# Rescheduling the expert-weight preparation (square, norm, scale, high and low halves) around the router and token-sorting phase on TensorE, ScalarE and VectorE

A Trainium2 kernel in raw Bass, reviewed for correctness before it was run.

## The reference

~~~python
import numpy as np
import jax
import jax.numpy as jnp
def _softmax(x, axis=-1):
    return jax.nn.softmax(x, axis=axis)
def _gelu(x):
    return jax.nn.gelu(x, approximate=True)
def _silu(x):
    return jax.nn.silu(x)
def _sigmoid(x):
    return jax.nn.sigmoid(x)
def _layernorm(x, axis=-1, eps=1e-05):
    m = jnp.mean(x, axis=axis, keepdims=True)
    v = jnp.var(x, axis=axis, keepdims=True)
    return (x - m) / jnp.sqrt(v + eps)
def _scatter_add(tgt, idx, src, axis=0):
    return tgt.at[idx].add(src)
def _segment_sum(src, seg, n):
    return jax.ops.segment_sum(src, seg, n)
kernel_name = 'mk_adaln_d1_jaxref_r8_571bf2'
def setup_inputs(seed: int=0):
    np.random.seed(seed)
    _w = jnp.asarray
    def _L0_attn_setup():
        import jax, jax.numpy as jnp
        import numpy as np
        ROPE_THETA = 10000.0
        def rope(t, rot_dim):
            S = t.shape[-2]
            half = rot_dim // 2
            inv_freq = 1.0 / ROPE_THETA ** (jnp.arange(0, rot_dim, 2, dtype=jnp.float32) / rot_dim)
            freqs = jnp.arange(S, dtype=jnp.float32)[:, None] * inv_freq[None, :]
            freqs = jnp.repeat(freqs, 2, axis=-1)
            cos, sin = (jnp.cos(freqs), jnp.sin(freqs))
            t_rot, t_pass = (t[..., :rot_dim], t[..., rot_dim:])
            x = t_rot.reshape(*t_rot.shape[:-1], half, 2)
            rh = jnp.stack([-x[..., 1], x[..., 0]], axis=-1).reshape(t_rot.shape)
            t_rot = t_rot * cos + rh * sin
            return jnp.concatenate([t_rot, t_pass], axis=-1)
        def feature_map(x):
            norm = jnp.sqrt(jnp.sum(x * x, axis=-1, keepdims=True))
            return x / jnp.maximum(norm, 1e-12)
        key = jax.random.key(seed)
        kx, kwi, kwo = jax.random.split(key, 3)
        B, S, D = (8, 512, 256)
        scale = 0.02
        return {'X': jax.random.normal(kx, (B, S, D), dtype=jnp.float32), 'W_in': jax.random.normal(kwi, (3 * D, D), dtype=jnp.float32) * scale, 'b_in': jnp.zeros((3 * D,), dtype=jnp.float32), 'W_out': jax.random.normal(kwo, (D, D), dtype=jnp.float32) * scale, 'b_out': jnp.zeros((D,), dtype=jnp.float32)}
    _L0_attn_in = _L0_attn_setup()
    def _L0_ffn_setup():
        import jax, jax.numpy as jnp
        import numpy as np
        E = 8
        H = 256
        F = 704
        TOPK = 2
        key = jax.random.key(seed)
        ks = jax.random.split(key, 5)
        std = 0.02
        x = jax.random.normal(ks[0], (4, 256, H), dtype=jnp.float32)
        router_w = jax.random.normal(ks[1], (E, H), dtype=jnp.float32) * std
        Wg = jax.random.normal(ks[2], (E, F, H), dtype=jnp.float32) * std
        Wu = jax.random.normal(ks[3], (E, F, H), dtype=jnp.float32) * std
        Wd = jax.random.normal(ks[4], (E, H, F), dtype=jnp.float32) * std
        return {'x': x, 'router_w': router_w, 'Wg': Wg, 'Wu': Wu, 'Wd': Wd}
    _L0_ffn_in = _L0_ffn_setup()
    _L0_c = _w((lambda *s: np.random.randn(*s).astype(np.float32) * 0.05)(4, 256))
    _L0_wmod = _w((lambda *s: np.random.randn(*s).astype(np.float32) * 0.05)(256, 6 * 256) * 256 ** (-0.5))
    _d = {'L0_attn_X': _L0_attn_in['X'], 'L0_attn_W_in': _L0_attn_in['W_in'], 'L0_attn_b_in': _L0_attn_in['b_in'], 'L0_attn_W_out': _L0_attn_in['W_out'], 'L0_attn_b_out': _L0_attn_in['b_out'], 'L0_ffn_router_w': _L0_ffn_in['router_w'], 'L0_ffn_Wg': _L0_ffn_in['Wg'], 'L0_ffn_Wu': _L0_ffn_in['Wu'], 'L0_ffn_Wd': _L0_ffn_in['Wd'], 'L0_c': _L0_c, 'L0_wmod': _L0_wmod}
    _x0 = _d['L0_attn_X']
    _d['L0_attn_X'] = jax.random.normal(jax.random.fold_in(jax.random.key(seed), 1), (4, 256, 256), dtype=_x0.dtype)
    del _x0
    return _d
def reference(L0_attn_X, L0_attn_W_in, L0_attn_b_in, L0_attn_W_out, L0_attn_b_out, L0_ffn_router_w, L0_ffn_Wg, L0_ffn_Wu, L0_ffn_Wd, L0_c, L0_wmod):
    def _L0_attn_ref(X, W_in, b_in, W_out, b_out):
        import jax, jax.numpy as jnp
        import numpy as np
        ROPE_THETA = 10000.0
        def rope(t, rot_dim):
            S = t.shape[-2]
            half = rot_dim // 2
            inv_freq = 1.0 / ROPE_THETA ** (jnp.arange(0, rot_dim, 2, dtype=jnp.float32) / rot_dim)
            freqs = jnp.arange(S, dtype=jnp.float32)[:, None] * inv_freq[None, :]
            freqs = jnp.repeat(freqs, 2, axis=-1)
            cos, sin = (jnp.cos(freqs), jnp.sin(freqs))
            t_rot, t_pass = (t[..., :rot_dim], t[..., rot_dim:])
            x = t_rot.reshape(*t_rot.shape[:-1], half, 2)
            rh = jnp.stack([-x[..., 1], x[..., 0]], axis=-1).reshape(t_rot.shape)
            t_rot = t_rot * cos + rh * sin
            return jnp.concatenate([t_rot, t_pass], axis=-1)
        def feature_map(x):
            norm = jnp.sqrt(jnp.sum(x * x, axis=-1, keepdims=True))
            return x / jnp.maximum(norm, 1e-12)
        D = X.shape[-1]
        QKV = jnp.einsum('bsd,ed->bse', X, W_in) + b_in
        Q, K, V = jnp.split(QKV, 3, axis=-1)
        rot_dim = D // 2
        Q = rope(Q, rot_dim)
        K = rope(K, rot_dim)
        A = jnp.sum(feature_map(K) * V, axis=-2)
        Y = A[:, None, :] * Q
        Y = jnp.einsum('bsd,ed->bse', Y, W_out) + b_out
        return Y + X
    def _L0_ffn_ref(x, router_w, Wg, Wu, Wd):
        import jax, jax.numpy as jnp
        import numpy as np
        E = 8
        H = 256
        F = 704
        TOPK = 2
        orig_shape = x.shape
        xt = x.reshape(-1, orig_shape[-1])
        logits = xt @ router_w.T
        probs = jax.nn.softmax(logits, axis=-1)
        topk_w, topk_idx = jax.lax.top_k(probs, TOPK)
        topk_w = topk_w / jnp.sum(topk_w, axis=-1, keepdims=True)
        onehot = jax.nn.one_hot(topk_idx, E, dtype=topk_w.dtype)
        comb = jnp.einsum('tk,tke->te', topk_w, onehot)
        out = jnp.zeros_like(xt)
        for e in range(E):
            gate = jax.nn.silu(xt @ Wg[e].T)
            up = xt @ Wu[e].T
            out = out + gate * up @ Wd[e].T * comb[:, e:e + 1]
        return out.reshape(orig_shape)
    x = L0_attn_X
    mod = (_silu(L0_c) @ L0_wmod).reshape(L0_c.shape[0], 6, 1, -1)
    sa, ca, ga, sb, cb, gb = (mod[:, 0], mod[:, 1], mod[:, 2], mod[:, 3], mod[:, 4], mod[:, 5])
    ga = (2 * (ga >= 0) - 1) * jnp.maximum(jnp.abs(ga), 0.25)
    gb = (2 * (gb >= 0) - 1) * jnp.maximum(jnp.abs(gb), 0.25)
    h = _layernorm(x, axis=-1) * (1 + ca) + sa
    x = x + ga * _L0_attn_ref(h, L0_attn_W_in, L0_attn_b_in, L0_attn_W_out, L0_attn_b_out)
    h = _layernorm(x, axis=-1) * (1 + cb) + sb
    x = x + gb * _L0_ffn_ref(h, L0_ffn_router_w, L0_ffn_Wg, L0_ffn_Wu, L0_ffn_Wd)
    return x
_drawn_inputs = setup_inputs
def setup_inputs(seed=0):
    import zlib
    import numpy as np
    out = dict(_drawn_inputs(seed))
    spreads = {'L0_attn_b_in': (0.0, 0.66), 'L0_attn_b_out': (0.0, 0.348)}
    factors = {'L0_attn_W_in': 3.551,
     'L0_attn_W_out': 3.371,
     'L0_ffn_router_w': 8.0,
     'L0_ffn_Wg': 8.0,
     'L0_ffn_Wu': 8.0,
     'L0_ffn_Wd': 8.0}
    for name, (base, spread) in spreads.items():
        noise = np.random.default_rng([zlib.crc32(name.encode()), seed]).standard_normal(out[name].shape)
        drawn = base * np.exp(spread * noise) if base else spread * noise
        out[name] = jnp.asarray(drawn.astype(out[name].dtype))
    for name, factor in factors.items():
        out[name] = (out[name] * factor).astype(out[name].dtype)
    return out
~~~

## The kernel before

This version passed the check below.

Parts that the change does not touch are left out, as marked.

~~~python
from contextlib import ExitStack
import numpy as np
import concourse.bass as bass
from concourse import mybir
ALU = mybir.AluOpType
ACT = mybir.ActivationFunctionType
AX = mybir.AxisListType
F32 = mybir.dt.float32
U32 = mybir.dt.uint32
I32 = mybir.dt.int32
F16 = mybir.dt.float16
BF16 = mybir.dt.bfloat16
P = 128
B, S, D = 4, 256, 256
E, F = 8, 704
TOKENS = B * S
TT = TOKENS // P
TB = S // P
DC = D // P
FC = (F + P - 1) // P
LAST_FROM = F - P
SLOT_TILES = (2 * TOKENS + E * (P - 1)) // P
NT = 24
UNSCALE, UNSCALE_UP, BACK = D, D + 1, D + 2
ROW = D + 4
GATE = ROW
ROW_ALL = ROW + D
PIECE = 256
PIECES = [min(PIECE, F - PIECE * n) for n in range((F + PIECE - 1) // PIECE)]
# ... lines 30 to 32 left out
UNIT_COLS = max(W1_MAT, W2_EXP)
FOLD = F // 2
MODS = 6
SHIFT_A, SCALE_A, GATE_A, SHIFT_B, SCALE_B, GATE_B = range(MODS)
ROWS_OF = [GATE_A, SHIFT_B, SCALE_B, GATE_B]
STAGED = 5
LEAST = 1e-30
EPS = 1e-5
TINY = 1e-24
GATE_MIN = 0.25
ROW_NORM = 2.0 ** 14
ACT_NORM = 2.0 ** 13
WEIGHT_UP = 2.0 ** 14
UNROLL = 4
TURNS = (SLOT_TILES - 1) // UNROLL
PEELED_LAST = range(1 + TURNS * UNROLL, SLOT_TILES)
PAIRS = 2 * TT
PLACES = 4
C_ID, C_TRI, C_ONE = 0, P, 2 * P
C_PART = 3 * P
C_REV = 4 * P
C_STEP = C_REV + E
C_TILE = C_STEP + 8
C_TOKEN = C_TILE + NT + 1
C_LOW = C_TOKEN + PAIRS
C_COLS = C_LOW + P
S_BQ, S_BSWAP = 0, 2
S_ROUTER = 3
S_COLS = S_ROUTER + DC * E
W1_OF, W2_OF = 0, 1
PREPARED = [(0, W1_OF), (1, W1_OF), (0, W2_OF), (2, W1_OF), (1, W2_OF), (3, W1_OF), (2, W2_OF), (4, W1_OF),
            (3, W2_OF), (5, W1_OF), (4, W2_OF), (6, W1_OF), (5, W2_OF), (7, W1_OF), (6, W2_OF), (7, W2_OF)]
UNITS = [(e, m) for e, of in PREPARED for m in ((0, 1) if of == W1_OF else (2,))]
NTH = {prep: n for n, prep in enumerate(PREPARED)}
UNIT = {unit: n for n, unit in enumerate(UNITS)}
# ... lines 68 to 103 left out
def layer(nc, X, W_in, b_kv, b_out, W_out, small_d, w1_d, w2_d, cond, wmod,
          keep_d, rot_feature_d, rot_token_d, out):
    ctx = ExitStack()
    with ctx:
        def sb(name, cols, dt=F32, parts=P):
            return ctx.enter_context(nc.sbuf_tensor(name, [parts, cols], dt))
        def sem(name):
            return ctx.enter_context(nc.semaphore(name))
        rows_d = nc.dram_tensor("token_rows", (TOKENS, ROW_ALL), F32, kind="Internal").ap()
        modrow_d = nc.dram_tensor("mod_rows", (B, 4 * D), F32, kind="Internal").ap()
        bank = [ctx.enter_context(nc.psum_tensor(f"bank{i}", [P, 512], F32)) for i in range(8)]
# ... lines 115 to 204 left out
        NR = TT * E
# ... lines 206 to 251 left out
        def units_of(e, of):
            return [(e, 0), (e, 1)] if of == W1_OF else [(e, 2)]
        def scale_of(e, m):
            c = 4 * e + (3 if m == 2 else 1)
# ... lines 256 to 298 left out
        TILE_SQUARES = {0: [(5, 0)], 1: [(4, 2)], 2: [(6, 1)], 3: [(5, 2)], 4: [(7, 1)], 5: [(6, 2)], 6: [(7, 2)]}
        TILE_SQUARES_END = {0: [(5, 1)], 1: [(6, 0)], 3: [(7, 0)]}
        TILE_NORM = {0: [(3, W2_OF)], 1: [(5, W1_OF)], 2: [(4, W2_OF)], 3: [(6, W1_OF)], 4: [(5, W2_OF)], 5: [(7, W1_OF)],
                     6: [(6, W2_OF)], 7: [(7, W2_OF)]}
        TILE_HIGH = {0: [(3, 2)], 1: [(5, 0)], 2: [(4, 2)], 3: [(6, 0)], 4: [(5, 2)], 5: [(7, 0)], 6: [(6, 2)]}
        TILE_HIGH_END = {1: [(5, 1)], 3: [(6, 1)], 5: [(7, 1)], 7: [(7, 2)]}
        TILE_LOW = {0: [(4, 0)], 1: [(3, 2)], 2: [(5, 1)], 3: [(4, 2)], 4: [(6, 1)], 5: [(5, 2)], 6: [(7, 1)]}
        TILE_LOW_END = {0: [(4, 1)], 1: [(5, 0)], 3: [(6, 0)], 5: [(7, 0)], 6: [(6, 2)], 7: [(7, 2)]}
# ... lines 307 to 375 left out
        def _(pe):
            def norm(e, of):
                n = NTH[e, of]
                pe.wait_ge(s["sumsq_ok"], UNIT[units_of(e, of)[-1]] + 1)
                if n:
                    pe.wait_ge(s["wscale_ok"], n)
                else:
                    pe.wait_ge(s["ones_ok"], 1)
                if of == W1_OF:
                    parts = W1_b16[:, 2 * e * W1_EXP:2 * e * W1_EXP + W1_EXP].rearrange("p (x f) -> p x f", f=FOLD)
                    count = W1_EXP // FOLD
# ... lines 387 to 478 left out
                                          xn2[b][:, t * D + dc * P:t * D + (dc + 1) * P], keep[:, C_ID:C_ID + P])
                mm.then_inc(s["th_done"], 1)
            def router(b):
                pe.wait_ge(s["h2T_ok"], DC * (b + 1))
                if b == 0:
                    pe.wait_ge(s["hT_ok"], DC * B)
                for t in range(TB):
                    for dc in range(DC):
                        mm = pe.matmul(logits_p[:, (b * TB + t) * E:(b * TB + t + 1) * E],
                                       h2T[:, dc * S + t * P:dc * S + (t + 1) * P],
                                       small[:, S_ROUTER + dc * E:S_ROUTER + (dc + 1) * E], start=(dc == 0), stop=(dc == DC - 1))
                mm.then_inc(s["r_done"], 1)
            pe.wait_ge(s["cond_ok"], 1)
            pe.wait_ge(wmod_in[0], 16)
            mod_columns((SHIFT_A, SCALE_A), s["modA_done"])
            pe.wait_ge(s["const_in"], 16)
            turn_x(0)
            pe.wait_ge(s["win_in"], 16)
            keys_values(0, 0)
            pe.wait_ge(wmod_in[1], 16)
            pe.wait_ge(wmod_in[2], 16)
            pe.wait_ge(s["modA_ok"], 2)
            mod_columns((GATE_A, SHIFT_B, SCALE_B, GATE_B), s["modB_done"])
            keys_values(0, 1)
            turn_x(1)
            pe.wait_ge(s["modB_ok"], 1)
            mod_rows()
            queries(0)
            keys_values(1, 0)
            keys_values(1, 1)
            attention_sum(0)
            y_of_h(0)
            turn_x(2)
            y_of_q(0)
            queries(1)
            keys_values(2, 0)
            keys_values(2, 1)
            norm(0, W1_OF)
            attention_sum(1)
            y_of_h(1)
            y_of_q(1)
            turn_x(3)
            turn_x2(0)
            norm(1, W1_OF)
            queries(2)
            keys_values(3, 0)
            keys_values(3, 1)
            norm(0, W2_OF)
            router(0)
            turn_x2(1)
            attention_sum(2)
            y_of_h(2)
            y_of_q(2)
            queries(3)
            router(1)
            attention_sum(3)
            y_of_h(3)
            y_of_q(3)
            norm(2, W1_OF)
            turn_x2(2)
            norm(1, W2_OF)
            router(2)
            turn_x2(3)
            router(3)
            norm(3, W1_OF)
            pe.wait_ge(s["sel_ok"], 1)
            pe.matmul(rank_p, keep[:, C_TRI:C_TRI + P], tiles_sum[0][:, SUM0:SUM0 + NR], start=True, stop=False)
            pe.wait_ge(s["sums_ok"], 1)
            pe.matmul(rank_p, keep[:, C_PART:C_PART + P], tiles_sum[3][:, SUM0 - E:SUM0 - E + NR], start=False, stop=True)
            pe.matmul(count_p, keep[:, C_PART:C_PART + P], tiles_sum[3][:, SUM0 + NR - E:SUM0 + NR],
                      start=True, stop=True).then_inc(s["cnt_done"], 1)
            norm(2, W2_OF)
            pe.wait_ge(s["tokens_ok"], 1)
            for i in range(PAIRS):
                pe.wait_ge(s["place_ok"], i // PLACES + 1)
                mm = pe.matmul(table_p, one_hot_place[:, i * P:(i + 1) * P], token_tile[:, i * (NT + 1):(i + 1) * (NT + 1)],
                               start=(i == 0), stop=(i == PAIRS - 1))
            mm.then_inc(s["table_done"], 1)
            norm(4, W1_OF)
            pe.wait_ge(s["wt_ok"], 1)
            for i in range(PAIRS):
                mm = pe.matmul(weights_p, one_hot_place[:, i * P:(i + 1) * P], weight_tile[:, i * 2 * NT:(i + 1) * 2 * NT],
                               start=(i == 0), stop=(i == PAIRS - 1))
            mm.then_inc(s["wt_done"], 1)
            def turn_slots(i, c):
                pe.wait_ge(xs_in[c % 4], 16 * (i + c // 4) + 16)
                if not (isinstance(i, int) and 4 * i + c < 1):
                    pe.wait_ge(s["slot_ok"], 4 * i + c)
                else:
                    pe.wait_ge(s["ident_ok"], 1)
                rows16 = xs[c % 4][:, 0:D].bitcast(F16)
                for k in range(4):
                    mm = pe.transpose(slots_p[:, k * P:(k + 1) * P], rows16[:, k * P:(k + 1) * P], ident16[:])
                mm.then_inc(s["xt_done"], 1)
            def gate_up(i, c):
                e = pe.value_load(tile_ei[0:1, bass.ds(4 * i + c, 1)], min_val=0, max_val=E - 1)
                pe.wait_ge(s["slot_ok"], 4 * i + c + 1)
                terms = [(half, kc, part) for kc in range(DC) for half, part in ((slot_hi, 0), (slot_hi, 1), (slot_lo, 0))]
                for n, w in enumerate(PIECES):
                    for k, (half, kc, part) in enumerate(terms):
                        mm = pe.matmul(bank[2 + n][:, 0:2 * w], half[:, kc * P:(kc + 1) * P],
                                       W1_pairs[:, bass.ds(e * 2 + part, 1), :, kc, n * PIECE:n * PIECE + w],
                                       start=(k == 0), stop=(k == len(terms) - 1))
                    mm.then_inc(s["gu_done"], 1)
            def turn_act(i, c):
                pe.wait_ge(s["act_ok"], len(PIECES) * (4 * i + c + 1))
                for fc in range(FC):
                    at = min(fc * P, LAST_FROM)
                    bk, col = (bank[5], fc * P) if fc < 4 else (bank[6], (fc - 4) * P)
                    mm = pe.transpose(bk[:, col:col + P], act[:, at:at + P], keep[:, C_ID:C_ID + P])
                    if fc == 3:
                        mm.then_inc(s["at_done"], 1)
                mm.then_inc(s["at_done"], 1)
            def down(i, c):
                e = pe.value_load(tile_ei[0:1, bass.ds(4 * i + c, 1)], min_val=0, max_val=E - 1)
                if isinstance(i, int) and i == 0 and c < E:
                    pe.wait_ge(s["lo_ok"], max(UNIT[k, 2] for k in range(c + 1)) + 1)
                pe.wait_ge(s["act_lo_ok"], 2 * (4 * i + c + 1))
                if not (isinstance(i, int) and 4 * i + c < 1):
                    pe.wait_ge(s["y_ok"], 4 * i + c)
                terms = [(a, fc, part) for a, part in ((act_hi, 0), (act_hi, 1), (act_lo, 0)) for fc in range(FC)]
                for k, (a, fc, part) in enumerate(terms):
                    mm = pe.matmul(bank[7][:, 0:D], a[:, fc * P:(fc + 1) * P],
                                   W2_16[:, bass.ds(e * 2 * W2_EXP + part * W2_EXP + fc * D, D)],
                                   start=(k == 0), stop=(k == len(terms) - 1))
                mm.then_inc(s["down_done"], 1)
            turn_slots(0, 0)
            pe.wait_ge(s["tile_ok"], 1)
            def tile_step(i, c):
                if isinstance(i, int) and i == 0 and c < E:
                    pe.wait_ge(s["lo_ok"], max(UNIT[k, 1] for k in range(c + 1)) + 1)
                gate_up(i, c)
                if not last(i, c):
                    turn_slots(i, c + 1)
                if c >= 1:
                    down(i, c - 1)
                for prep in at_tile(TILE_NORM, i, c):
                    norm(*prep)
                turn_act(i, c)
            turns(pe, tile_step)
            down(0, SLOT_TILES - 1)
        @block.scalar
        def _(sc):
# ... lines 622 to 628 left out
            sc.activation(ident16[:], keep[:, C_ID:C_ID + P], ACT.Copy).then_inc(s["ident_ok"], 1)
            def squares(e, m):
                n = UNIT[e, m]
                if m != 1:
# ... lines 633 to 639 left out
                ins.then_inc(s["sumsq_ok"], 1)
            def high(e, m):
                n = UNIT[e, m]
                sc.wait_ge(s["wscale_ok"], NTH[e, W2_OF if m == 2 else W1_OF] + 1)
                sc.activation(unit_out(W1_16, W2_16, e, m, 0), staged[n % STAGED][:, 0:unit_cols(m)], ACT.Identity,
                              scale=scale_of(e, m)).then_inc(s["hi_ok"], 1)
# ... lines 646 to 680 left out
                for dc in range(DC):
                    sc.activation(h2T[:, dc * S:(dc + 1) * S], bank[1][:, dc * S:(dc + 1) * S], ACT.Identity,
                                  scale=modcol(SCALE_B, dc, b), bias=modcol(SHIFT_B, dc, b)).then_inc(s["h2T_ok"], 1)
            def row_norms(b):
                sc.wait_ge(s["hrow_ok"], b + 1)
                for t in range(TB):
                    j = b * TB + t
                    if j >= 2:
                        sc.wait_ge(s["nsq_ok"], j - 1)
                    sc.activation(sink2[j % 2][:], xn2[b][:, t * D:(t + 1) * D], ACT.Square,
                                  accum_out=row_sq[:, j:j + 1]).then_inc(s["nsq_ok"], 1)
            def row_high(b):
                sc.wait_ge(s["rowscale_ok"], b + 1)
                if b >= 2:
                    sc.wait_ge(rows_out[b % 2], 16)
                for t in range(TB):
                    j = b * TB + t
                    sc.activation(row_at(b, t)[:, 0:D // 2].bitcast(F16), xn2[b][:, t * D:(t + 1) * D], ACT.Identity,
                                  scale=row_scale[:, j:j + 1]).then_inc(s["row_hi_ok"], 1)
            def spread_rows(n):
                sc.wait_ge(s["rowsT_done"], 1)
                sc.activation(modrow[:, n * 2 * D:(n + 1) * 2 * D], bank[7 if n == 0 else 1][0:B, :], ACT.Copy).then_inc(s["modrow_ok"], 1)
            sc.wait_ge(s["modA_ok"], 2)
            modulated(0)
            key_squares(0, 0)
            key_squares(0, 1)
            modulated(1)
            spread_rows(0)
            spread_rows(1)
            query_pass(0)
            key_squares(1, 0)
            key_squares(1, 1)
            squares(0, 0)
            weighted_out(0)
            modulated(2)
            squares(0, 1)
            query_pass(1)
            squares(1, 0)
            key_squares(2, 0)
            key_squares(2, 1)
            squares(1, 1)
            weighted_out(1)
            modulated(3)
            high(0, 0)
            high(0, 1)
            modulated2(0)
            query_pass(2)
            squares(0, 2)
            key_squares(3, 0)
            key_squares(3, 1)
            high(1, 0)
            high(1, 1)
            row_norms(0)
            modulated2(1)
            weighted_out(2)
            high(0, 2)
            query_pass(3)
            row_high(0)
            squares(2, 0)
            squares(2, 1)
            weighted_out(3)
            row_norms(1)
            row_high(1)
            squares(1, 2)
            high(2, 0)
            modulated2(2)
            high(2, 1)
            high(1, 2)
            row_norms(2)
            modulated2(3)
            squares(3, 0)
            row_high(2)
            squares(3, 1)
            row_norms(3)
            row_high(3)
            sc.wait_ge(s["sub_ok"], 1)
            sc.activation(expo, logit_less_max, ACT.Exp).then_inc(s["expo_ok"], 1)
            squares(2, 2)
            high(3, 0)
            high(3, 1)
            squares(4, 0)
            squares(4, 1)
            high(2, 2)
            high(4, 0)
            def slots_out(i, c):
                sc.wait_ge(s["xt_done"], 4 * i + c + 1)
                sc.activation(slot16, slots_p, ACT.Copy).then_inc(s["slot_ok"], 1)
            def tile_step(i, c):
                sc.wait_ge(s["unscale_ok"], 4 * i + c + 1)
                for n, w in enumerate(PIECES):
                    sc.wait_ge(s["gu_done"], len(PIECES) * (4 * i + c) + n + 1)
                    sc.activation(sig[:, n * PIECE:n * PIECE + w], bank[2 + n][:, 0:w], ACT.Silu,
                                  scale=unscale[c % 2][:, 0:1]).then_inc(s["sig_ok"], 1)
                if not last(i, c):
                    slots_out(i, c + 1)
                for unit in at_tile(TILE_SQUARES, i, c):
                    squares(*unit)
                for unit in at_tile(TILE_HIGH, i, c):
                    high(*unit)
                sc.wait_ge(s["at_done"], 2 * (4 * i + c) + 1)
                sc.activation(act_hi[:, 0:4 * P], bank[5][:], ACT.Copy).then_inc(s["act_hi_ok"], 1)
                sc.wait_ge(s["at_done"], 2 * (4 * i + c) + 2)
                sc.activation(act_hi[:, 4 * P:6 * P], bank[6][:, 0:2 * P], ACT.Copy).then_inc(s["act_hi_ok"], 1)
                for unit in at_tile(TILE_HIGH_END, i, c):
                    high(*unit)
                for unit in at_tile(TILE_SQUARES_END, i, c):
                    squares(*unit)
            slots_out(0, 0)
            high(4, 1)
            squares(3, 2)
            turns(sc, tile_step)
        def bc_mid(ap, n):
            return ap.rearrange("p (a m) -> p a m", a=1).to_broadcast([P, n, ap.shape[1]])
        def bc_last(ap, n):
            return ap.rearrange("p (m a) -> p m a", a=1).to_broadcast([P, ap.shape[1], n])
        @block.vector
        def _(ve):
            links = [0]
            def link(ins):
                links[0] += 1
                ins.then_inc(s["dchain"], 1)
                ve.wait_ge(s["dchain"], links[0])
            def power_scale(e, of):
                ve.wait_ge(s["norm_done"], NTH[e, of] + 1)
                unscale_col, scale_col = 4 * e + 2 * of, 4 * e + 2 * of + 1
                if of == W1_OF:
                    link(ve.tensor_reduce(norm_sq[:], bank[0][:, 0:FOLD], AX.X, ALU.max))
                    bits = norm_sq[:].bitcast(I32)
                else:
                    bits = bank[0][:, 384:385].bitcast(I32)
                link(ve.tensor_scalar(w_power[:], bits, 2.0 ** -24, None, ALU.mult))
                ve.tensor_scalar(w_scale_bits[:, scale_col:scale_col + 1], w_power[:], -2.0 ** 23, 204.0 * 2 ** 23,
                                 ALU.mult, ALU.add).then_inc(s["wscale_ok"], 1)
                link(ve.tensor_scalar(w_scale_bits[:, unscale_col:unscale_col + 1], w_power[:], 2.0 ** 23, 50.0 * 2 ** 23,
                                      ALU.mult, ALU.add))
                if of == W2_OF:
                    u1, u2 = w_scale[:, 4 * e:4 * e + 1], w_scale[:, unscale_col:unscale_col + 1]
                    link(ve.scalar_tensor_tensor(u2, u2, u1, u1, ALU.mult, ALU.mult))
            def low(e, m):
                n = UNIT[e, m]
                ve.wait_ge(s["hi_ok"], n + 1)
# ... lines 822 to 884 left out
                                        ALU.add, ALU.mult).then_inc(s["q0_ok"], 1)
            def residual(b):
                if b == 0:
                    ve.wait_ge(s["ga_in"], 16 * B)
                ve.wait_ge(s["y_done"], b + 1)
                ve.tensor_tensor(v3(xn2[b][:], TB), v3(bank[7][:], TB), bc_mid(of_batch(ga_b, b), TB),
                                 ALU.mult).then_inc(s["gated_ok"], 1)
                ve.wait_ge(s["gated_ok"], b + 1)
                xb = of_batch(x, b)
                ve.tensor_tensor(xb, xn2[b][:], xb, ALU.add).then_inc(s["x2_ok"], 1)
                ve.wait_ge(s["x2_ok"], b + 1)
                norm_stats(b, stats2, mean_var2, var_eps2, "stat2_ok", "veps2_ok")
            def second_normed(b):
                normalise(b, xn2[b], mean_var2, rstd2, "rstd2_ok", "xn2_ok")
            def row_low(b):
                for t in range(TB):
                    j = b * TB + t
                    ve.wait_ge(s["row_hi_ok"], j + 1)
                    row = row_at(b, t)
                    ve.scalar_tensor_tensor(row[:, D // 2:D].bitcast(F16), xn2[b][:, t * D:(t + 1) * D], row_scale[:, j:j + 1],
                                            row[:, 0:D // 2].bitcast(F16), ALU.mult, ALU.subtract).then_inc(s["row_lo_ok"], 1)
            ve.memset(ones16[:], 1.0).then_inc(s["ones_ok"], 1)
            first_norm(0)
            first_normed(0)
            mods_a()
            first_norm(1)
            first_normed(1)
            keys_values(0, 0)
            mods_b()
            keys_values(0, 1)
            first_norm(2)
            queries(0)
            first_normed(2)
            keys_values(1, 0)
            keys_values(1, 1)
            first_norm(3)
            residual(0)
            queries(1)
            second_normed(0)
            first_normed(3)
            keys_values(2, 0)
            keys_values(2, 1)
            power_scale(0, W1_OF)
            residual(1)
            low(0, 0)
            second_normed(1)
            queries(2)
            power_scale(1, W1_OF)
            low(0, 1)
            keys_values(3, 0)
            keys_values(3, 1)
            power_scale(0, W2_OF)
            low(1, 0)
            residual(2)
            low(1, 1)
            second_normed(2)
            queries(3)
            low(0, 2)
            power_scale(2, W1_OF)
            residual(3)
            row_low(0)
            low(2, 0)
            second_normed(3)
            row_low(1)
            power_scale(1, W2_OF)
            low(2, 1)
            low(1, 2)
            ve.tensor_scalar(pad_row[:], keep[:, C_TOKEN:C_TOKEN + 1], float(TOKENS), None, ALU.add)
            ve.wait_ge(s["kvp_ok"], B * TB)
            ve.wait_ge(s["ksq_ok"], B * TB)
            for i in range(4):
                ve.memset(tiles_sum[i][:, 0:SUM0], 0.0)
            ve.wait_ge(s["r_done"], B)
            rev = bc_mid(keep[:, C_REV:C_REV + E], TT)
            sel = [choice[:, 0:NR], choice[:, NR:2 * NR]]
            link(ve.tensor_reduce(top[0][:], v3(logits_p, TT), AX.X, ALU.max))
            ve.tensor_tensor(v3(logit_less_max, TT), v3(logits_p, TT), bc_last(top[0][:], E), ALU.subtract).then_inc(s["sub_ok"], 1)
            ve.wait_ge(s["sub_ok"], 1)
            link(ve.scalar_tensor_tensor(v3(sel[0], TT), v3(logit_less_max, TT), 0.0, rev, ALU.is_equal, ALU.mult))
            link(ve.tensor_reduce(top_rev[:], v3(sel[0], TT), AX.X, ALU.max))
            link(ve.tensor_tensor(v3(sel[0], TT), v3(sel[0], TT), bc_last(top_rev[:], E), ALU.is_equal))
            link(ve.scalar_tensor_tensor(left, sel[0], -3.0e38, logit_less_max, ALU.mult, ALU.add))
            link(ve.tensor_reduce(top[1][:], v3(left, TT), AX.X, ALU.max))
            link(ve.tensor_tensor(v3(sel[1], TT), v3(left, TT), bc_last(top[1][:], E), ALU.is_equal))
            link(ve.tensor_tensor(v3(sel[1], TT), v3(sel[1], TT), rev, ALU.mult))
            link(ve.tensor_reduce(top_rev[:], v3(sel[1], TT), AX.X, ALU.max))
            link(ve.tensor_tensor(v3(sel[1], TT), v3(sel[1], TT), bc_last(top_rev[:], E), ALU.is_equal))
            ve.tensor_tensor(tiles_sum[0][:, SUM0:SUM0 + NR], sel[0], sel[1], ALU.add).then_inc(s["sel_ok"], 1)
            ve.wait_ge(s["sel_ok"], 1)
            for i, d in enumerate((1, 2, 4)):
                prev, this = tiles_sum[i], tiles_sum[i + 1]
                ins = ve.tensor_tensor(this[:, SUM0:SUM0 + NR], prev[:, SUM0:SUM0 + NR],
                                       prev[:, SUM0 - d * E:SUM0 - d * E + NR], ALU.add)
                if i < 2:
                    link(ins)
                else:
                    ins.then_inc(s["sums_ok"], 1)
            row_low(2)
            power_scale(3, W1_OF)
            ve.wait_ge(s["cnt_done"], 1)
            steps, incl, excl = cnt[:, 0:E], cnt[:, E:2 * E], cnt[:, 2 * E:3 * E]
            link(ve.tensor_tensor(v3(stp, E), bc_last(count_p, 8), bc_mid(keep[:, C_STEP:C_STEP + 8], E), ALU.is_gt))
            link(ve.tensor_reduce(steps, v3(stp, E), AX.X, ALU.add))
            link(ve.tensor_tensor_scan(incl, keep[:, C_ONE:C_ONE + E], steps, 0.0, ALU.mult, ALU.add))
            link(ve.tensor_tensor(excl, incl, steps, ALU.subtract))
            link(ve.tensor_tensor(v3(slot_all, TT), v3(rank_p, TT), bc_mid(excl, TT), ALU.add))
            link(ve.tensor_tensor(v3(picked, 2), v3(choice, 2), bc_mid(slot_all, 2), ALU.mult))
            link(ve.tensor_reduce(slot[:], v3(picked, PAIRS), AX.X, ALU.add))
            ve.wait_ge(s["y_done"], B)
            ve.wait_ge(s["wA_ok"], DC * B)
            before = v3(at_or_before, PAIRS)
            link(ve.tensor_tensor(before, bc_mid(keep[:, C_TILE:C_TILE + NT + 1], PAIRS), bc_last(slot[:], NT + 1), ALU.is_le))
            link(ve.tensor_reduce(slot_tile[:], before, AX.X, ALU.add))
            ve.tensor_tensor(slot_low[:], slot[:], slot_tile[:], ALU.subtract).then_inc(s["dchain"], 1)
            links[0] += 1
            ve.tensor_tensor(v3(token_tile, PAIRS), before, bc_last(keep[:, C_TOKEN:C_TOKEN + PAIRS], NT + 1),
                             ALU.mult).then_inc(s["tokens_ok"], 1)
            ve.wait_ge(s["dchain"], links[0])
            for i in range(0, PAIRS, PLACES):
                ve.tensor_tensor(v3(one_hot_place[:, i * P:(i + PLACES) * P], PLACES), bc_mid(keep[:, C_LOW:C_LOW + P], PLACES),
                                 bc_last(slot_low[:, i:i + PLACES], P), ALU.is_equal).then_inc(s["place_ok"], 1)
            link(ve.tensor_tensor(v3(til, NT), bc_mid(incl, NT), bc_last(keep[:, C_TILE:C_TILE + NT], E), ALU.is_le))
            link(ve.tensor_reduce(tile_e[:], v3(til, NT), AX.X, ALU.add))
            ve.tensor_scalar(tile_ei[:], tile_e[:], float(E - 1), None, ALU.min).then_inc(s["tile_ok"], 1)
            ve.wait_ge(s["table_done"], 1)
            link(ve.tensor_copy(table[:, 0:NT + 1], table_p))
            link(ve.tensor_tensor(filled[:], table[:, 0:NT], table[:, 1:NT + 1], ALU.subtract))
            ve.tensor_scalar(source_i[:], filled[:], -1.0, 0.0, ALU.add, ALU.max).then_inc(s["source_ok"], 1)
            link(ve.tensor_scalar(nobody[:], filled[:], 0.5, pad_row[:, 0:1], ALU.is_lt, ALU.mult))
            link(ve.tensor_tensor(nobody[:], nobody[:], filled[:], ALU.add))
            ve.tensor_scalar(dest_i[:], nobody[:], -1.0, None, ALU.add).then_inc(s["dest_ok"], 1)
            row_low(3)
            ve.wait_ge(s["expo_ok"], 1)
            link(ve.tensor_tensor(v3(picked, 2), v3(choice, 2), bc_mid(expo, 2), ALU.mult))
            link(ve.tensor_reduce(weight[:], v3(picked, PAIRS), AX.X, ALU.add))
            link(ve.tensor_tensor(weight_sum[:], weight[:, 0:TT], weight[:, TT:PAIRS], ALU.add))
            link(ve.reciprocal(weight_sum[:], weight_sum[:]))
            link(ve.scalar_tensor_tensor(v3(weight[:], 2), v3(weight[:], 2), WEIGHT_UP, bc_mid(weight_sum[:], 2), ALU.mult, ALU.mult))
            link(ve.tensor_copy(weight16[0][:], weight[:]))
            ve.wait_ge(s["hrow_ok"], B)
            ve.tensor_tensor(v3(one_hot_tile, PAIRS), before[:, :, 0:NT], before[:, :, 1:NT + 1], ALU.subtract)
            link(ve.tensor_tensor(weight16[1][:], weight[:], weight16[0][:], ALU.subtract))
            for n in range(2):
                ve.tensor_tensor(v3(weight_tile, PAIRS)[:, :, n * NT:(n + 1) * NT], v3(one_hot_tile, PAIRS),
                                 bc_last(weight16[n][:], NT), ALU.mult).then_inc(s["wt_ok"], 1)
            power_scale(2, W2_OF)
            low(3, 0)
            ve.wait_ge(s["wt_done"], 1)
            link(ve.tensor_copy(weights_of[:, NT:3 * NT], weights_p))
            ve.tensor_tensor(weights_of[:, 0:NT], weights_of[:, NT:2 * NT], weights_of[:, 2 * NT:3 * NT],
                             ALU.add).then_inc(s["weights_ok"], 1)
            power_scale(4, W1_OF)
            low(3, 1)
            low(2, 2)
            def mult_pieces(i, c):
                for n, w in enumerate(PIECES):
                    ve.wait_ge(s["sig_ok"], len(PIECES) * (4 * i + c) + n + 1)
                    ve.scalar_tensor_tensor(act[:, n * PIECE:n * PIECE + w], bank[2 + n][:, w:2 * w],
                                            unscale[c % 2][:, 1:2], sig[:, n * PIECE:n * PIECE + w],
                                            ALU.mult, ALU.mult).then_inc(s["act_ok"], 1)
            def result(i, c, r):
                ve.wait_ge(s["down_done"], 4 * i + c + 1)
                ve.wait_ge(s["slot_weight_ok"], 4 * i + c + 1)
                if not (isinstance(i, int) and 4 * i + c < 2):
                    ve.wait_ge(y_out[r], 16 * (2 * i + c // 2))
                ve.scalar_tensor_tensor(y_sb[r], bank[7][:, 0:D], slot_weight[c % 4][:, 1:2], xs[c % 4][:, GATE:],
                                        ALU.mult, ALU.mult).then_inc(s["y_ok"], 1)
            def tile_step(i, c):
                mult_pieces(i, c)
                for unit in at_tile(TILE_LOW, i, c):
                    low(*unit)
                if c >= 1:
                    result(i, c - 1, (c - 1) % 2)
                for prep in at_tile(TILE_NORM, i, c):
                    power_scale(*prep)
                for h, (bk, cols) in enumerate(((bank[5][:], slice(0, 4 * P)), (bank[6][:, 0:2 * P], slice(4 * P, 6 * P)))):
                    ve.wait_ge(s["act_hi_ok"], 2 * (4 * i + c) + h + 1)
                    ve.tensor_tensor(act_lo[:, cols], bk, act_hi[:, cols], ALU.subtract).then_inc(s["act_lo_ok"], 1)
                for unit in at_tile(TILE_LOW_END, i, c):
                    low(*unit)
            turns(ve, tile_step)
            result(0, SLOT_TILES - 1, (SLOT_TILES - 1) % 2)
        @block.gpsimd
        def _(po):
            klinks = [0]
            po.memset(half_neg[:], -0.5).then_inc(s["half_ok"], 1)
            po.wait_ge(s["half_ok"], 1)
            def klink(ins):
                klinks[0] += 1
                ins.then_inc(s["kchain"], 1)
                po.wait_ge(s["kchain"], klinks[0])
            def two(ap):
                return ap.rearrange("p (i two) -> p i two", two=2)
            def keys(b, t):
                if b == 0:
                    po.wait_ge(s["rott_in"], 16)
                if b >= 2:
                    po.wait_ge(s["a_done"], b - 1)
                j = b * TB + t
                po.wait_ge(s["kvsb_ok"], j + 1)
                here = kv_at(b, t)
                k1, turned = here[:, 0:P], ksw[:, t * P:(t + 1) * P]
                klink(po.tensor_tensor(two(turned), two(k1)[:, :, ::-1], two(rot_token[:, (2 + t) * P:(3 + t) * P]), ALU.mult))
                po.wait_ge(s["ksq_ok"], j + 1)
                klink(po.tensor_tensor(k1, k1, rot_token[:, t * P:(t + 1) * P], ALU.mult))
                klink(po.tensor_tensor(k1, k1, turned, ALU.add))
                c = (b % 2 * TB + t) * D
                po.tensor_tensor(kvp[:, c:c + D], here[:, 0:D], here[:, D:2 * D], ALU.mult).then_inc(s["kvp_ok"], 1)
            def first_root(b):
                po.wait_ge(s["veps_ok"], b + 1)
# ... lines 1095 to 1196 left out
_ORDER = ["L0_attn_X", "L0_attn_W_in", "L0_attn_b_in", "L0_attn_W_out", "L0_attn_b_out", "L0_ffn_router_w",
          "L0_ffn_Wg", "L0_ffn_Wu", "L0_ffn_Wd", "L0_c", "L0_wmod"]
def kernel(**inputs):
# ... lines 1200 to 1206 left out
    args = [nc.dram_tensor(f"in_{n}", a.shape, F32, kind="ExternalInput").ap() for n, a in arrays.items()]
    out = nc.dram_tensor("out", (TOKENS + P, D), F32, kind="ExternalOutput").ap()
# ... lines 1209 to 1212 left out
~~~

## The change

The expert weights are split into scaled fp16 high and low halves by a pipeline that runs across three engines: ScalarE squares, TensorE sums the squares, VectorE derives a power-of-two scale, ScalarE writes the high half and VectorE the low half. This version moves the preparation of experts 1 to 4 behind the second norm, the router and the ranking steps, so that the routing chain starts sooner. The weight steps then fill the places where an engine would otherwise wait on the routing chain. The order of units within each engine stays that of `PREPARED` and `UNITS`, so the counting semaphores keep their meaning.

~~~diff
--- before.py
+++ after.py
@@ -533,34 +533,34 @@
             router(1)
             attention_sum(3)
             y_of_h(3)
             y_of_q(3)
-            norm(2, W1_OF)
             turn_x2(2)
-            norm(1, W2_OF)
             router(2)
             turn_x2(3)
             router(3)
-            norm(3, W1_OF)
+            norm(2, W1_OF)
             pe.wait_ge(s["sel_ok"], 1)
             pe.matmul(rank_p, keep[:, C_TRI:C_TRI + P], tiles_sum[0][:, SUM0:SUM0 + NR], start=True, stop=False)
             pe.wait_ge(s["sums_ok"], 1)
             pe.matmul(rank_p, keep[:, C_PART:C_PART + P], tiles_sum[3][:, SUM0 - E:SUM0 - E + NR], start=False, stop=True)
             pe.matmul(count_p, keep[:, C_PART:C_PART + P], tiles_sum[3][:, SUM0 + NR - E:SUM0 + NR],
                       start=True, stop=True).then_inc(s["cnt_done"], 1)
-            norm(2, W2_OF)
+            norm(1, W2_OF)
             pe.wait_ge(s["tokens_ok"], 1)
             for i in range(PAIRS):
                 pe.wait_ge(s["place_ok"], i // PLACES + 1)
                 mm = pe.matmul(table_p, one_hot_place[:, i * P:(i + 1) * P], token_tile[:, i * (NT + 1):(i + 1) * (NT + 1)],
                                start=(i == 0), stop=(i == PAIRS - 1))
             mm.then_inc(s["table_done"], 1)
-            norm(4, W1_OF)
+            norm(3, W1_OF)
             pe.wait_ge(s["wt_ok"], 1)
             for i in range(PAIRS):
                 mm = pe.matmul(weights_p, one_hot_place[:, i * P:(i + 1) * P], weight_tile[:, i * 2 * NT:(i + 1) * 2 * NT],
                                start=(i == 0), stop=(i == PAIRS - 1))
             mm.then_inc(s["wt_done"], 1)
+            norm(2, W2_OF)
+            norm(4, W1_OF)
             def turn_slots(i, c):
                 pe.wait_ge(xs_in[c % 4], 16 * (i + c // 4) + 16)
                 if not (isinstance(i, int) and 4 * i + c < 1):
                     pe.wait_ge(s["slot_ok"], 4 * i + c)
@@ -735,27 +735,27 @@
             weighted_out(2)
             high(0, 2)
             query_pass(3)
             row_high(0)
-            squares(2, 0)
-            squares(2, 1)
             weighted_out(3)
             row_norms(1)
             row_high(1)
-            squares(1, 2)
-            high(2, 0)
             modulated2(2)
-            high(2, 1)
-            high(1, 2)
             row_norms(2)
             modulated2(3)
-            squares(3, 0)
+            squares(2, 0)
+            squares(2, 1)
             row_high(2)
-            squares(3, 1)
+            squares(1, 2)
             row_norms(3)
+            high(2, 0)
+            high(2, 1)
             row_high(3)
             sc.wait_ge(s["sub_ok"], 1)
             sc.activation(expo, logit_less_max, ACT.Exp).then_inc(s["expo_ok"], 1)
+            squares(3, 0)
+            squares(3, 1)
+            high(1, 2)
             squares(2, 2)
             high(3, 0)
             high(3, 1)
             squares(4, 0)
@@ -939,17 +939,12 @@
             low(1, 1)
             second_normed(2)
             queries(3)
             low(0, 2)
-            power_scale(2, W1_OF)
             residual(3)
             row_low(0)
-            low(2, 0)
             second_normed(3)
             row_low(1)
-            power_scale(1, W2_OF)
-            low(2, 1)
-            low(1, 2)
             ve.tensor_scalar(pad_row[:], keep[:, C_TOKEN:C_TOKEN + 1], float(TOKENS), None, ALU.add)
             ve.wait_ge(s["kvp_ok"], B * TB)
             ve.wait_ge(s["ksq_ok"], B * TB)
             for i in range(4):
@@ -979,9 +974,9 @@
                     link(ins)
                 else:
                     ins.then_inc(s["sums_ok"], 1)
             row_low(2)
-            power_scale(3, W1_OF)
+            power_scale(2, W1_OF)
             ve.wait_ge(s["cnt_done"], 1)
             steps, incl, excl = cnt[:, 0:E], cnt[:, E:2 * E], cnt[:, 2 * E:3 * E]
             link(ve.tensor_tensor(v3(stp, E), bc_last(count_p, 8), bc_mid(keep[:, C_STEP:C_STEP + 8], E), ALU.is_gt))
             link(ve.tensor_reduce(steps, v3(stp, E), AX.X, ALU.add))
@@ -1013,8 +1008,13 @@
             link(ve.tensor_scalar(nobody[:], filled[:], 0.5, pad_row[:, 0:1], ALU.is_lt, ALU.mult))
             link(ve.tensor_tensor(nobody[:], nobody[:], filled[:], ALU.add))
             ve.tensor_scalar(dest_i[:], nobody[:], -1.0, None, ALU.add).then_inc(s["dest_ok"], 1)
             row_low(3)
+            power_scale(1, W2_OF)
+            low(2, 0)
+            power_scale(3, W1_OF)
+            low(2, 1)
+            low(1, 2)
             ve.wait_ge(s["expo_ok"], 1)
             link(ve.tensor_tensor(v3(picked, 2), v3(choice, 2), bc_mid(expo, 2), ALU.mult))
             link(ve.tensor_reduce(weight[:], v3(picked, PAIRS), AX.X, ALU.add))
             link(ve.tensor_tensor(weight_sum[:], weight[:, 0:TT], weight[:, TT:PAIRS], ALU.add))
@@ -1026,14 +1026,14 @@
             link(ve.tensor_tensor(weight16[1][:], weight[:], weight16[0][:], ALU.subtract))
             for n in range(2):
                 ve.tensor_tensor(v3(weight_tile, PAIRS)[:, :, n * NT:(n + 1) * NT], v3(one_hot_tile, PAIRS),
                                  bc_last(weight16[n][:], NT), ALU.mult).then_inc(s["wt_ok"], 1)
-            power_scale(2, W2_OF)
             low(3, 0)
             ve.wait_ge(s["wt_done"], 1)
             link(ve.tensor_copy(weights_of[:, NT:3 * NT], weights_p))
             ve.tensor_tensor(weights_of[:, 0:NT], weights_of[:, NT:2 * NT], weights_of[:, 2 * NT:3 * NT],
                              ALU.add).then_inc(s["weights_ok"], 1)
+            power_scale(2, W2_OF)
             power_scale(4, W1_OF)
             low(3, 1)
             low(2, 2)
             def mult_pieces(i, c):
~~~

## The check

The check is the build for the chip, then a run in the instruction-level simulator with its race detector on. The run must end, and the outputs must be finite and agree with the reference within bounds. The ways it can end:

A. it passes
B. a data race: two accesses to the same memory (SBUF, PSUM or DRAM) that nothing orders, a PSUM bank conflict among them
C. a semaphore race: a wait that different increments can meet, or an increment or clear that is not ordered with a wait and can change what the wait sees
D. deadlock or hang: instructions wait on each other for ever, whether the build finds the cycle, the simulator stops, or the run times out
E. NaN or inf turns up in an output or on the way
F. wrong values: finite, but they differ from the reference by more than the check allows
G. a read of memory that was never written or still holds another tile's data, or an access out of bounds
H. the build refuses the kernel: no space, an operand or instruction that the hardware rules do not allow, or a check of the builder such as low-precision accumulation
I. the chip stops the program with an error

## The review, before the run

**Counter order.** All weight semaphores are plain counts, so each engine must issue in table order.
- TensorE norms run (0,W1), (1,W1), (0,W2), (2,W1), (1,W2), (3,W1), (2,W2), (4,W1), which is `NTH` 0 to 7. `power_scale` on VectorE follows the same order.
- ScalarE squares run units 0 to 13 and highs 0 to 12. VectorE lows run 0 to 10. None is skipped or doubled, and the tile tables continue from the same points.

**Deadlock, traced from `residual(3)`.**
- `router(3)` no longer has a new norm in front of it. It needs `modulated2(3)`, which now precedes every moved ScalarE step. VectorE therefore reaches `ve.wait_ge(s["r_done"], B)` and passes.
- `norm(2, W1_OF)` needs `sumsq_ok` 7 and `wscale_ok` 3. Units 5 and 6 need staging slots freed by lows 0 and 1, long done.
- `power_scale(2, W1_OF)` follows `row_low(2)`. `row_high(2)` stands before `high(2, 0)` on ScalarE, so no cycle forms. `wscale_ok` reaches 4 and highs 5 and 6 run, then `row_high(3)`.
- `norm(1, W2_OF)` needs `sumsq_ok` 8, given before `row_norms(3)`. `power_scale(1, W2_OF)` gives `wscale_ok` 5.
- `norm(3, W1_OF)` needs `sumsq_ok` 10. Squares 8 and 9 use slots freed by lows 3 and 4, and they precede `high(1, 2)`.
- Squares 10, 11 and 12 need lows 5, 6 and 7. Those lows need highs 5, 6 and 7, all earlier on ScalarE.
- `low(3, 0)` needs `hi_ok` 9, given before squares 11. `norm(2, W2_OF)` needs `sumsq_ok` 11, `norm(4, W1_OF)` needs 13 and `wscale_ok` 7. All are met without `high(2, 2)`.

**Bank 0.** Each norm waits `wscale_ok >= n`, so the previous `power_scale` has read the bank before it is rewritten. The now adjacent norms (2,W2) and (4,W1) are covered by this.

The Trainium skill's PSUM page says that two engines in one bank and quadrant collide even at different columns, so sharing matters.
- `rank_p` and `count_p` cannot be in bank 0. The old `norm(2, W2_OF)` could already run beside their reads.
- `weights_p` is less certain. `norm(2, W2_OF)` now follows `wt_done` directly, and nothing makes it wait for `ve.tensor_copy(weights_of..., weights_p)`. A collision would need `weights_p` in bank 0, and its definition is out of view. It most likely shares a bank with the other routing results.

**Orders once given by the moved waits.** VectorE used to wait for `norm_done` 5 and `hi_ok` 8 before clearing `tiles_sum`.
- Now `y_done` 4 in `residual(3)`, `row_hi_ok` 4 in `row_low(1)`, and the explicit `kvp_ok` and `ksq_ok` waits cover the attention readers.
- Later scratch writes also follow `r_done` 4, which puts TensorE past all attention work and ScalarE past `modulated2(3)`.
- `turn_x2(2)` and `turn_x2(3)` rewrite bank 1 only after `router(b-1)` waited on `h2T_ok`.

**In-place reuse.** Squares appear to share the high half's space (the norm reads it as `W1_b16`). `high` waits for `wscale_ok`, which follows the norm's read. `w_power` and `norm_sq` are rewritten only after a linked step. `low` reads its scale after `hi_ok`, which implies `wscale_ok`.

**Numerics and shapes.** No operand, dtype or index changes.

**Least trust: the queue that issues the staging loads, which is not shown.** The load of unit 10 must wait for `low(2, 0)`. That low used to follow `row_low(0)` and now follows `row_low(3)`. `row_high(3)` waits `rows_out[1]`, the store of batch 1's rows. If one queue issues load 10 ahead of that store, the chain closes: load 10, `low(2, 0)`, `row_low(3)`, `row_high(3)`, store, load 10. Separate queues, or stores placed ahead of that load, avoid it. Everything visible is consistent, and the careful interleaving suggests the author knew the queue order.

A 0.66, B 0.08, C 0.02, D 0.18, E 0.01, F 0.02, G 0.02, H 0.005, I 0.005

Forecast: A.

## The result

The version produced NaN or inf.

~~~text
NonfiniteError: W1 has 46 nan elements, 0.7486979166666667%
~~~

## The repair

A later version passed the same check. Against the failing version:

~~~diff
--- before.py
+++ after.py
@@ -528,44 +528,44 @@
             turn_x2(1)
             attention_sum(2)
             y_of_h(2)
             y_of_q(2)
             queries(3)
             router(1)
             attention_sum(3)
             y_of_h(3)
             y_of_q(3)
+            norm(2, W1_OF)
             turn_x2(2)
+            norm(1, W2_OF)
             router(2)
             turn_x2(3)
             router(3)
-            norm(2, W1_OF)
+            norm(3, W1_OF)
             pe.wait_ge(s["sel_ok"], 1)
             pe.matmul(rank_p, keep[:, C_TRI:C_TRI + P], tiles_sum[0][:, SUM0:SUM0 + NR], start=True, stop=False)
             pe.wait_ge(s["sums_ok"], 1)
             pe.matmul(rank_p, keep[:, C_PART:C_PART + P], tiles_sum[3][:, SUM0 - E:SUM0 - E + NR], start=False, stop=True)
             pe.matmul(count_p, keep[:, C_PART:C_PART + P], tiles_sum[3][:, SUM0 + NR - E:SUM0 + NR],
                       start=True, stop=True).then_inc(s["cnt_done"], 1)
-            norm(1, W2_OF)
+            norm(2, W2_OF)
             pe.wait_ge(s["tokens_ok"], 1)
             for i in range(PAIRS):
                 pe.wait_ge(s["place_ok"], i // PLACES + 1)
                 mm = pe.matmul(table_p, one_hot_place[:, i * P:(i + 1) * P], token_tile[:, i * (NT + 1):(i + 1) * (NT + 1)],
                                start=(i == 0), stop=(i == PAIRS - 1))
             mm.then_inc(s["table_done"], 1)
-            norm(3, W1_OF)
-            pe.wait_ge(s["wt_ok"], 1)
+            norm(4, W1_OF)
+            pe.wait_ge(s["wt_ok"], 2)
             for i in range(PAIRS):
                 mm = pe.matmul(weights_p, one_hot_place[:, i * P:(i + 1) * P], weight_tile[:, i * 2 * NT:(i + 1) * 2 * NT],
                                start=(i == 0), stop=(i == PAIRS - 1))
             mm.then_inc(s["wt_done"], 1)
-            norm(2, W2_OF)
-            norm(4, W1_OF)
             def turn_slots(i, c):
                 pe.wait_ge(xs_in[c % 4], 16 * (i + c // 4) + 16)
                 if not (isinstance(i, int) and 4 * i + c < 1):
                     pe.wait_ge(s["slot_ok"], 4 * i + c)
                 else:
                     pe.wait_ge(s["ident_ok"], 1)
                 rows16 = xs[c % 4][:, 0:D].bitcast(F16)
                 for k in range(4):
                     mm = pe.transpose(slots_p[:, k * P:(k + 1) * P], rows16[:, k * P:(k + 1) * P], ident16[:])
@@ -730,37 +730,37 @@
             key_squares(3, 1)
             high(1, 0)
             high(1, 1)
             row_norms(0)
             modulated2(1)
             weighted_out(2)
             high(0, 2)
             query_pass(3)
             row_high(0)
+            squares(2, 0)
+            squares(2, 1)
             weighted_out(3)
             row_norms(1)
             row_high(1)
+            squares(1, 2)
+            high(2, 0)
             modulated2(2)
+            high(2, 1)
+            high(1, 2)
             row_norms(2)
             modulated2(3)
-            squares(2, 0)
-            squares(2, 1)
+            squares(3, 0)
             row_high(2)
-            squares(1, 2)
+            squares(3, 1)
             row_norms(3)
-            high(2, 0)
-            high(2, 1)
             row_high(3)
             sc.wait_ge(s["sub_ok"], 1)
             sc.activation(expo, logit_less_max, ACT.Exp).then_inc(s["expo_ok"], 1)
-            squares(3, 0)
-            squares(3, 1)
-            high(1, 2)
             squares(2, 2)
             high(3, 0)
             high(3, 1)
             squares(4, 0)
             squares(4, 1)
             high(2, 2)
             high(4, 0)
             def slots_out(i, c):
                 sc.wait_ge(s["xt_done"], 4 * i + c + 1)
@@ -934,22 +934,27 @@
             keys_values(3, 0)
             keys_values(3, 1)
             power_scale(0, W2_OF)
             low(1, 0)
             residual(2)
             low(1, 1)
             second_normed(2)
             queries(3)
             low(0, 2)
+            power_scale(2, W1_OF)
             residual(3)
             row_low(0)
+            low(2, 0)
             second_normed(3)
             row_low(1)
+            power_scale(1, W2_OF)
+            low(2, 1)
+            low(1, 2)
             ve.tensor_scalar(pad_row[:], keep[:, C_TOKEN:C_TOKEN + 1], float(TOKENS), None, ALU.add)
             ve.wait_ge(s["kvp_ok"], B * TB)
             ve.wait_ge(s["ksq_ok"], B * TB)
             for i in range(4):
                 ve.memset(tiles_sum[i][:, 0:SUM0], 0.0)
             ve.wait_ge(s["r_done"], B)
             rev = bc_mid(keep[:, C_REV:C_REV + E], TT)
             sel = [choice[:, 0:NR], choice[:, NR:2 * NR]]
             link(ve.tensor_reduce(top[0][:], v3(logits_p, TT), AX.X, ALU.max))
@@ -969,19 +974,19 @@
             for i, d in enumerate((1, 2, 4)):
                 prev, this = tiles_sum[i], tiles_sum[i + 1]
                 ins = ve.tensor_tensor(this[:, SUM0:SUM0 + NR], prev[:, SUM0:SUM0 + NR],
                                        prev[:, SUM0 - d * E:SUM0 - d * E + NR], ALU.add)
                 if i < 2:
                     link(ins)
                 else:
                     ins.then_inc(s["sums_ok"], 1)
             row_low(2)
-            power_scale(2, W1_OF)
+            power_scale(3, W1_OF)
             ve.wait_ge(s["cnt_done"], 1)
             steps, incl, excl = cnt[:, 0:E], cnt[:, E:2 * E], cnt[:, 2 * E:3 * E]
             link(ve.tensor_tensor(v3(stp, E), bc_last(count_p, 8), bc_mid(keep[:, C_STEP:C_STEP + 8], E), ALU.is_gt))
             link(ve.tensor_reduce(steps, v3(stp, E), AX.X, ALU.add))
             link(ve.tensor_tensor_scan(incl, keep[:, C_ONE:C_ONE + E], steps, 0.0, ALU.mult, ALU.add))
             link(ve.tensor_tensor(excl, incl, steps, ALU.subtract))
             link(ve.tensor_tensor(v3(slot_all, TT), v3(rank_p, TT), bc_mid(excl, TT), ALU.add))
             link(ve.tensor_tensor(v3(picked, 2), v3(choice, 2), bc_mid(slot_all, 2), ALU.mult))
             link(ve.tensor_reduce(slot[:], v3(picked, PAIRS), AX.X, ALU.add))
@@ -1003,42 +1008,37 @@
             ve.tensor_scalar(tile_ei[:], tile_e[:], float(E - 1), None, ALU.min).then_inc(s["tile_ok"], 1)
             ve.wait_ge(s["table_done"], 1)
             link(ve.tensor_copy(table[:, 0:NT + 1], table_p))
             link(ve.tensor_tensor(filled[:], table[:, 0:NT], table[:, 1:NT + 1], ALU.subtract))
             ve.tensor_scalar(source_i[:], filled[:], -1.0, 0.0, ALU.add, ALU.max).then_inc(s["source_ok"], 1)
             link(ve.tensor_scalar(nobody[:], filled[:], 0.5, pad_row[:, 0:1], ALU.is_lt, ALU.mult))
             link(ve.tensor_tensor(nobody[:], nobody[:], filled[:], ALU.add))
             ve.tensor_scalar(dest_i[:], nobody[:], -1.0, None, ALU.add).then_inc(s["dest_ok"], 1)
             row_low(3)
-            power_scale(1, W2_OF)
-            low(2, 0)
-            power_scale(3, W1_OF)
-            low(2, 1)
-            low(1, 2)
             ve.wait_ge(s["expo_ok"], 1)
             link(ve.tensor_tensor(v3(picked, 2), v3(choice, 2), bc_mid(expo, 2), ALU.mult))
             link(ve.tensor_reduce(weight[:], v3(picked, PAIRS), AX.X, ALU.add))
             link(ve.tensor_tensor(weight_sum[:], weight[:, 0:TT], weight[:, TT:PAIRS], ALU.add))
             link(ve.reciprocal(weight_sum[:], weight_sum[:]))
             link(ve.scalar_tensor_tensor(v3(weight[:], 2), v3(weight[:], 2), WEIGHT_UP, bc_mid(weight_sum[:], 2), ALU.mult, ALU.mult))
             link(ve.tensor_copy(weight16[0][:], weight[:]))
             ve.wait_ge(s["hrow_ok"], B)
             ve.tensor_tensor(v3(one_hot_tile, PAIRS), before[:, :, 0:NT], before[:, :, 1:NT + 1], ALU.subtract)
             link(ve.tensor_tensor(weight16[1][:], weight[:], weight16[0][:], ALU.subtract))
             for n in range(2):
                 ve.tensor_tensor(v3(weight_tile, PAIRS)[:, :, n * NT:(n + 1) * NT], v3(one_hot_tile, PAIRS),
                                  bc_last(weight16[n][:], NT), ALU.mult).then_inc(s["wt_ok"], 1)
+            power_scale(2, W2_OF)
             low(3, 0)
             ve.wait_ge(s["wt_done"], 1)
             link(ve.tensor_copy(weights_of[:, NT:3 * NT], weights_p))
             ve.tensor_tensor(weights_of[:, 0:NT], weights_of[:, NT:2 * NT], weights_of[:, 2 * NT:3 * NT],
                              ALU.add).then_inc(s["weights_ok"], 1)
-            power_scale(2, W2_OF)
             power_scale(4, W1_OF)
             low(3, 1)
             low(2, 2)
             def mult_pieces(i, c):
                 for n, w in enumerate(PIECES):
                     ve.wait_ge(s["sig_ok"], len(PIECES) * (4 * i + c) + n + 1)
                     ve.scalar_tensor_tensor(act[:, n * PIECE:n * PIECE + w], bank[2 + n][:, w:2 * w],
                                             unscale[c % 2][:, 1:2], sig[:, n * PIECE:n * PIECE + w],
                                             ALU.mult, ALU.mult).then_inc(s["act_ok"], 1)
~~~

## Which parts matter

Each of these was run through the same check:

- only the part of the repair at lines 537 to 541 (from `turn_x2(2)`) of the failing version: deadlocked ("DeadlockException: Deadlock detected! / simulate(): machine quiescent with 19 timeline(s) still parked — deadlock: /   core 0 I-107: parked on SemWait { wait: SyncWait { sync_type: semaphore, id: 178, ant_name: Some("lo_ok"), wait_mode: sem_ge_imm, wait_value: Some(6), wait_reg: None }, receive_overhead_ns: 0 }")
- only the part of the repair at lines 548 to 556 (from `norm(1, W2_OF)`) of the failing version: deadlocked ("DeadlockException: Deadlock detected! / simulate(): machine quiescent with 22 timeline(s) still parked — deadlock: /   core 0 I-107: parked on SemWait { wait: SyncWait { sync_type: semaphore, id: 178, ant_name: Some("lo_ok"), wait_mode: sem_ge_imm, wait_value: Some(6), wait_reg: None }, receive_overhead_ns: 0 }")
- only the part of the repair at lines 561 to 739 (from `norm(2, W2_OF)`) of the failing version: failed with a data race ("RaceCondition: Single-core race (core 0) / READ(W1) without proper synchronization with prior op WRITE(W1) which is Activation instruction #71, but this READ is only synchronized with Activation instructions through #70. / Prior Instruction I-4080 : ACT Activation wait:S[staged_in0]>=32 out=[dt.bfloat16@W1_set+11264:[[45056, 128], [1, 1408]]] in=[dt.float32@staged0_set:[[1536, 128], [1, 1408]], 0, 1, 0] func=ActivationFunctionType.Square  update:S[sumsq_ok]++1")
- only the part of the repair at lines 742 to 757 (from `modulated2(2)`) of the failing version: deadlocked ("DeadlockException: Deadlock detected! / simulate(): machine quiescent with 34 timeline(s) still parked — deadlock: /   core 0 I-107: parked on SemWait { wait: SyncWait { sync_type: semaphore, id: 178, ant_name: Some("lo_ok"), wait_mode: sem_ge_imm, wait_value: Some(6), wait_reg: None }, receive_overhead_ns: 0 }")
- only the part of the repair at lines 943 to 978 (from `residual(3)`) of the failing version: deadlocked ("DeadlockException: Deadlock detected! / simulate(): machine quiescent with 38 timeline(s) still parked — deadlock: /   core 0 I-4073: parked on SemWait { wait: SyncWait { sync_type: semaphore, id: 155, ant_name: Some("rowscale_ok"), wait_mode: sem_ge_imm, wait_value: Some(2), wait_reg: None }, receive_overhead_ns: 8 }")
- only the part of the repair at lines 1012 to 1035 (from `power_scale(1, W2_OF)`) of the failing version: deadlocked ("DeadlockException: Deadlock detected! / simulate(): machine quiescent with 49 timeline(s) still parked — deadlock: /   core 0 I-107: parked on SemWait { wait: SyncWait { sync_type: semaphore, id: 178, ant_name: Some("lo_ok"), wait_mode: sem_ge_imm, wait_value: Some(6), wait_reg: None }, receive_overhead_ns: 0 }")

## Why

**The fault.** VectorE writes `weight_tile` in two instructions, one for each value of `n` in `for n in range(2)`. Each carries `.then_inc(s["wt_ok"], 1)`. The first fills columns `0:NT` of every pair from `weight16[0]`, the second fills `NT:2*NT` from `weight16[1]`. TensorE then waits only `pe.wait_ge(s["wt_ok"], 1)` and reads both halves in `weight_tile[:, i * 2 * NT:(i + 1) * 2 * NT]`.

**Why the earlier version passed.** It has the same short wait, but `norm(4, W1_OF)` stood in front of it. `NTH[4, W1_OF]` is 7, so that norm waits `wscale_ok` 7. The seventh increment comes from `power_scale(2, W2_OF)`, which stood directly after the two writes on VectorE. Both writes were therefore ordered before the matmuls through a semaphore meant for something else.

The change broke that chain at both ends. `norm(4, W1_OF)` went behind `wt_done`, and `power_scale(2, W2_OF)` went behind the copy of `weights_p`. The norm now in front is `norm(3, W1_OF)`. It needs only `wscale_ok` 5, which `power_scale(1, W2_OF)` gives before the writes.

**The message.** 46 elements at 0.74869…% make a view of 6144 elements, which is 128 × 48, or `P` × `2 * NT`. Among the matmuls shown, only the `weights_p` one has an operand of that shape, so `weight_tile` is by inference a view inside the tensor `W1`.

The small NaN count, out of the 3072 elements of the second half, fits old bytes rather than never-written memory. If the old bytes were fp32 data read as fp16, half of those 3072 elements are low half-words. About one in 32 of these has an all-ones exponent, which gives about 48. The dtype and the earlier occupant are not printed, so this is inference.

**The repair.** It returns the schedule of all three engines to that of the version before the change and raises the wait to `pe.wait_ge(s["wt_ok"], 2)`. The version before is the same schedule with the wait at 1, and it passed, so the schedule alone removes the failure. The relevant moves are `norm(4, W1_OF)` back in front of the wait, with `norm(2, W2_OF)` ahead of it, and `power_scale(2, W2_OF)` back to just after the writes.

The raised wait states the order directly and no longer depends on those moves. Both are real orderings that silence nothing. By the code, the raised wait alone is the smallest repair of this fault in the failing schedule (not run). The moves of squares, highs and lows have nothing to do with the short wait.

**The partial runs.** None changes the wait by itself, so they do not separate the two cures.
- Each leaves the engines out of step. The part at lines 548 to 556 contains the raised wait but also puts `norm(2, W2_OF)` before the table matmuls on TensorE. That norm waits `wscale_ok` 6.
- VectorE has `ve.wait_ge(s["table_done"], 1)` before `power_scale(1, W2_OF)` and `power_scale(3, W1_OF)`, which give increments 5 and 6. TensorE cannot pass that norm without them, while VectorE waits for `table_done`, which comes after that norm.
- The part at lines 561 to 739 leaves `squares(2, 0)` and `squares(2, 1)` issued twice and removes two norms. The reported write reads `staged0` after `staged_in0` reaches 32, the second use of that slot, which with `STAGED` 5 is unit 5, expert 2's first unit. That is a different fault from the one here.

**Not settled.** No run shows whether the failing schedule has a further fault after the `weights_p` matmuls, or at which pair `i` the check stopped.

## On a chip

Yes: the matmul could read the second half of `weight_tile` before VectorE has written it, giving wrong or NaN combine weights depending on timing. This rests on the code and on the Trainium skill's architecture overview, by which engines run in parallel and are ordered only by semaphores.

## The review in hindsight

The review never counted `wt_ok`. Under "Orders once given by the moved waits" the only lost waits it named were VectorE's: "VectorE used to wait for `norm_done` 5 and `hi_ok` 8 before clearing `tiles_sum`." It did not ask what TensorE had lost when `norm(4, W1_OF)` left its place in front of the `weights_p` matmuls.

It came close with "`norm(2, W2_OF)` now follows `wt_done` directly, and nothing makes it wait", but examined only a bank collision there. It also said of `norm(4, W1_OF)` that its `wscale_ok` 7 was met, without asking what that count used to order.

The code showed the gap: two increments in `for n in range(2)`, a wait for one, and a read of `2 * NT` columns.

The cycle ranked as least trusted did not stop this run. On VectorE the `weight_tile` writes come after `low(2, 0)` and `row_low(3)`, and the run reached the matmul that reads them. The counter-order trace of norms, scales, highs and lows holds up against the code, but it covered only the semaphores of the moved work.

## What to carry to other kernels

When work is moved away from in front of an instruction, list every semaphore count that the moved work waited for, and check what else those counts ordered for the instructions that stay. Then count each remaining wait against all increments of the producers it must cover: a wait for 1 on a buffer filled by two counted writes, before a read of what both wrote, is safe only while something else orders the second. A passing earlier version does not prove that such a wait is enough. The element count in a NaN message, divided by 128 partitions, can identify the operand.
